# A change to a kernel

A Trainium2 kernel in raw Bass. Each change is traced through the code before it is run; then its result is given, and at the end why.

## The kernel

This version passes the check below. Parts that the changes do not touch are left out, as marked.

~~~python
import concourse.bass as bass
from concourse import mybir
# ... lines 3 to 8 stand in the diff
P = 128
C = 256
CT = C // P
NB, T = 4, 256
TOK = NB * T
TT = TOK // P
HALF = 512
NH = TOK // HALF
NCOND = 8
ROUND = 1.5 * 2.0 ** 23
# ... lines 19 to 21 left out
def half(h):
    return slice(h * HALF, (h + 1) * HALF)
def tile(i, n=P):
    return slice(i * n, (i + 1) * n)
def flat(a):
    return a.rearrange("p a b -> p (a b)")
class Steps:
    def __init__(self, nc, name):
        self.sem, self.n = nc.alloc_semaphore(name), 0
# ... lines 31 to 33 left out
class Signal:
    def __init__(self, sem, base=0):
        self.sem, self.base, self.total = sem, base, base
    def up(self, n=1):
        self.total += n
        return self.sem
    def at(self, n):
        return self.sem, self.base + n
class Kernel:
    def __init__(self, nc, d, out):
        self.nc, self.d, self.out = nc, d, out
        self.base = (nc.sbuf_base + 63) // 64 * 64
        self.signals, self.spare = {}, []
        self.v_steps, self.a_steps = Steps(nc, "vector_steps"), Steps(nc, "scalar_steps")
        self.fences = nc.alloc_semaphore("stage_fence")
        self.pairs = [nc.alloc_psum_tensor(f"bank{i}", [P, 2, 512], F32) for i in range(4)]
        self.banks = [self.pairs[i // 2][:, i % 2, :] for i in range(8)]
        b = self.buf
        self.XT, self.XC = b("residual", [P, CT, TOK]), b("conditioned", [P, CT, TOK])
        self.ident, self.identb = b("ident", [P, P]), b("identb", [P, P], BF16)
        self.ones = b("ones", [P, P])
# ... lines 55 to 60 left out
        self.low = self.base
        self.kv, self.kvg = b("side", [P, CT, TOK]), b("side_gain", [P, CT, TOK])
        self.ek, self.ekv = b("ek", [P, CT, TOK]), b("ekv", [P, CT, TOK])
        first = self.base
        self.m_cond = b("cond", [P, NB, d["cond"].shape[1]])
        self.at(first)
        self.euk = b("wkv_euk", [P, TOK])
        self.nf, self.df = b("wkv_nf", [P, TOK]), b("wkv_df", [P, TOK])
        self.nb = [b(f"wkv_nb{i}", [P, TOK]) for i in range(2)]
# ... lines 70 to 76 stand in the diff
        self.base += (size + 31) // 32 * 32
        return a
    def at(self, base):
        self.base = base
    def __getitem__(self, name):
        if name not in self.signals:
            self.signals[name] = Signal(*self.spare.pop(0)) if self.spare else Signal(self.nc.alloc_semaphore(name))
        return self.signals[name]
    def retire(self, *prefixes):
        for name in [n for n in self.signals if n.startswith(prefixes)]:
            old = self.signals.pop(name)
            self.spare.append((old.sem, old.total))
    def vcol(self, name, n=0):
        at = self.d["vec_offsets"][name] + n
        return self.vecs[:, at:at + 1]
    def eps_col(self, v):
        return self.eps[:, EPS[v]:EPS[v] + 1]
    def v_tick(self):
        return self.v_steps.tick()
    def a_tick(self):
        return self.a_steps.tick()
def fence(k, e, n, engine=True):
    if engine:
        e.drain().then_inc(k.fences, 1)
    e.wait_ge(k.fences, 4 * n)
def mm(e, out, pairs, start=True, stop=True):
    last = None
    for n, (lhs, rhs) in enumerate(pairs):
        last = e.matmul(out, lhs, rhs, start=start and n == 0, stop=stop and n == len(pairs) - 1, skip_group_check=True)
    return last
def split_pairs(ws, xs):
    return [(a, b) for w, x in zip(ws, xs) for a, b in ((w[0], x[0]), (w[0], x[1]), (w[1], x[0]))]
WKV_STEPS = 24
def wkv_vector(k, e, jobs):
    for at, (l, ct) in enumerate(jobs):
# ... lines 112 to 117 left out
        for b in range(NB):
            dec = k.decay[:, l, ct, b:b + 1]
            now, later = slice(b * T, (b + 1) * T), slice(b * T + 1, (b + 1) * T)
            for x, before, behind in ((k.ekv, k.nf, nb), (k.ek, k.df, db)):
                xs = x[:, ct, now]
                e.tensor_tensor_scan(before[:, later], xs[:, 0:T - 1], dec.to_broadcast([P, T - 1]), 0.0, ALU.add, ALU.mult).then_inc(k.v_steps.sem, 1)
                k.v_tick()
                yield
                e.tensor_tensor_scan(behind[:, now][:, ::-1], dec.to_broadcast([P, T]), xs[:, ::-1], 0.0, ALU.mult, ALU.add).then_inc(k.v_steps.sem, 1)
# ... lines 127 to 162 left out
def wkv_scalar(k, e, jobs):
    for l, ct in jobs:
# ... lines 165 to 171 left out
        e.activation(db[:, :], db[:, :], ACT.Ln).then_inc(k.a_steps.sem, 1)
        e.wait_ge(k.a_steps.sem, k.a_tick())
        e.activation(db[:, :], db[:, :], ACT.Exp, scale=-1.0).then_inc(k["wkv_inverse"].up(), 1)
        yield
def step(background, n):
    for _ in range(n):
        next(background, None)
# ... lines 179 to 181 left out
def condition_scalar(k, e, l):
    for ct in range(CT):
        e.activation(k.XC[:, ct, :], k.XT[:, ct, :], ACT.Sigmoid).then_inc(k["sigmoid"].up(), 1)
def condition_vector(k, e, l):
    e.wait_ge(*k["factor_ready"].at(2 * l + 2))
    for ct in range(CT):
        e.wait_ge(*k["sigmoid"].at(2 * l + ct + 1))
        e.tensor_tensor(k.XC[:, ct, :], k.XC[:, ct, :], k.factors[SLOT[l]][:, ct, :], ALU.mult).then_inc(k["conditioned"].up(), 1)
NORM_TILES = (2, 4, 4, 2, 2)
def squares_before(n):
    return sum(NORM_TILES[:n])
def norm_scalar(k, e, n, src, sq, rs, eps, first=None):
    tiles = NORM_TILES[n]
# ... lines 195 to 215 left out
def project_vector(k, e, bank0, done, n0=0, add=None):
# ... lines 217 to 272 left out
    e.activation(wv, wv, ACT.Exp, scale=-1.0).then_inc(k["decay_exp"].up(), 1)
# ... lines 274 to 276 left out
class Linear:
    PAIRS = [(b, t, jj) for b in range(NB) for t in range(4) for jj in range(2)]
    NPR = 3
    def __init__(self, k):
# ... lines 281 to 289 left out
        low = k.base
# ... lines 291 to 316 left out
def linear_vector(k, e):
# ... lines 318 to 329 left out
    for tt in range(TT):
        e.wait_ge(*k["l0_values"].at(tt + 1))
        e.tensor_copy(m.heads(m.v[:, tt, :]), k.banks[4 + tt % 4][:, 0:C].rearrange("p (h d) -> p h d", d=16)).then_inc(k["l0_values_out"].up(), 1)
    background = wkv_vector(k, e, [(1, 0), (1, 1)])
# ... lines 334 to 339 left out
            e.tensor_tensor(m.sm[2 * (n % m.NPR) + i][:, :], k.banks[2 * (n % m.NPR) + i][:, 0:T + P], m.decm[:, 4 * t + 2 * jj + i, :], ALU.mult).then_inc(k["l0_masked"].up(), 1)
# ... lines 341 to 353 left out
def linear_scalar(k, e):
# ... lines 355 to 369 left out
    background = wkv_scalar(k, e, [(1, 0), (1, 1)])
# ... lines 371 to 383 left out
def linear_tensor(k, e):
    m, banks = k.linear, k.banks
    e.wait_ge(*k["constants"].at(5))
    for n, part in enumerate((m.partq, m.partp)):
        e.wait_ge(*k["ternary_part"].at(n + 1))
        mm(e, banks[7 - n][:, 0:1], [(k.ones[:, :], part[:, 0:1])]).then_inc(k["ternary_sum"].up(), 1)
# ... lines 390 to 392 left out
    for n in range(16):
        base, t = (0, n // 2) if n < 8 else (2 * C, n // 2 - 4)
        if n >= 4:
            e.wait_ge(*(k["l0_qk_odd"] if n % 2 else k["l0_qk_even"]).at((n - 4) // 2 + 1))
        mm(e, banks[n % 4][:, :], [(m.wqkv[:, c, base + t * P:base + (t + 1) * P], m.sq[:, c, half(n % 2)]) for c in range(CT)]).then_inc(k["l0_qk"].up(), 1)
    for tt in range(TT):
# ... lines 399 to 404 left out
    for n in range(len(m.PAIRS) + 2):
# ... lines 406 to 417 left out
        if n >= 2:
            o = n - 2
            b, t, jj = m.PAIRS[o]
            bank = banks[6 + (o // 2) % 2]
# ... lines 422 to 434 left out
    project_tensor(k, e, m.wp, 4, m.q4, 0, k["l0_projected"])
def token_logits_tensor(k, e, w, n, done):
    for tt in range(TT):
        for c in range(CT):
            last = e.matmul(k.banks[0][:, tt * n:(tt + 1) * n], k.XC[:, c, tile(tt)], w[:, c, :], start=tt == 0 and c == 0, stop=c == CT - 1, skip_group_check=True)
    last.then_inc(done.up(), 1)
def rows_tensor(k, e, src, n, done):
    for tt in range(TT):
        last = e.transpose(k.banks[6 + tt // 4][0:n, tile(tt % 4)], src[:, tt, :], k.ident[:, :])
        if tt % 4 == 3:
            last.then_inc(done.up(), 1)
def rows_vector(k, e, n, dst, done):
    for h in range(NH):
        e.wait_ge(*done.at(h + 1))
        e.tensor_copy(dst[0:n, half(h)], k.banks[6 + h][0:n, :]).then_inc(k.v_steps.sem, 1)
        last = k.v_tick()
    return last
def pick_top(k, e, scores, taken, hot, revi, tmp, n, after):
    def bc(a):
        return a.unsqueeze(2).to_broadcast([P, TT, n])
    mx, src = tmp[:, 0, :, 0], scores
    e.wait_ge(k.v_steps.sem, after)
    if taken is not None:
        src = tmp[:, 1, :, 0:n]
        e.scalar_tensor_tensor(src, taken, -BIG, scores, ALU.mult, ALU.add).then_inc(k.v_steps.sem, 1)
        e.wait_ge(k.v_steps.sem, k.v_tick())
    e.tensor_reduce(mx, src, AX, ALU.max).then_inc(k.v_steps.sem, 1)
    e.wait_ge(k.v_steps.sem, k.v_tick())
    e.tensor_tensor(hot, src, bc(mx), ALU.is_equal).then_inc(k.v_steps.sem, 1)
    e.wait_ge(k.v_steps.sem, k.v_tick())
    e.tensor_tensor(hot, hot, revi, ALU.mult).then_inc(k.v_steps.sem, 1)
    e.wait_ge(k.v_steps.sem, k.v_tick())
    e.tensor_reduce(mx, hot, AX, ALU.max).then_inc(k.v_steps.sem, 1)
    e.wait_ge(k.v_steps.sem, k.v_tick())
    e.tensor_tensor(hot, revi, bc(mx), ALU.is_equal).then_inc(k.v_steps.sem, 1)
    return k.v_tick()
# ... lines 471 to 660 stand in the diff
    PAIRS = [(tt, t, jj) for tt in range(TT) for t in range(4) for jj in range(2)]
    def __init__(self, k):
        k.at(k.high)
        b, G = k.buf, self.W + self.NG
        self.KS = P + G
# ... lines 666 to 668 left out
        self.q4, self.k4 = b("b_q4", [P, 4, TOK]), b("b_k4", [P, 4, TOK])
        self.ks4 = b("b_ks4", [P, 4, NB * G])
        self.v, self.vs = b("b_v", [P, TT, 2 * C]), b("b_vs", [G, NB, 2 * C])
        low = k.base
# ... lines 673 to 675 left out
        self.st = b("b_st", [P, 3, 8])
# ... lines 677 to 679 left out
def banded_sync(k, e):
# ... lines 681 to 683 left out
    for b in range(NB):
        e.dma_start(m.small[:, :, b, m.W:m.W + m.NG], d["b_global"]).then_inc(k["load_b"].up(16), 16)
# ... lines 686 to 689 left out
def banded_vector(k, e):
    m, banks = k.banded, k.banks
# ... lines 692 to 694 left out
    for c in range(CT):
        e.tensor_tensor(m.xn[:, c, :], k.XC[:, c, :], m.rs[:, :], ALU.subtract).then_inc(k["b_centred"].up(), 1)
# ... lines 697 to 705 left out
    for tt in range(TT):
# ... lines 707 to 711 left out
    last = len(m.PAIRS)
    for n in range(last + 4):
        o = n - 2
        if 0 <= o < last:
# ... lines 716 to 719 left out
            e.tensor_tensor(s[:, :, :], s[:, :, :], m.st[:, 2, c:c + 2].unsqueeze(2).to_broadcast([P, 2, m.KS]), ALU.mult).then_inc(k["b_normal"].up(), 1)
# ... lines 721 to 737 left out
def banded_scalar(k, e):
    m, banks = k.banded, k.banks
# ... lines 740 to 748 left out
    for n, (dst, _, _, cols, t) in enumerate(banded_jobs(m)):
        if n % 2 == 0:
            e.wait_ge(*k["b_projected"].at(n + 1))
            e.copy(dst[:, t, cols], banks[n % 4][:, 0:cols.stop - cols.start]).then_inc(k["b_projected_even"].up(), 1)
    last = len(m.PAIRS)
    for n in range(last + 3):
        o = n - 3
        if 0 <= o < last:
            bank, p = banks[4 + o % 2], m.pt[o % m.NPT]
# ... lines 758 to 773 left out
def banded_tensor(k, e):
    m, banks = k.banded, k.banks
# ... lines 776 to 783 left out
    for n, (_, w, shared, cols, t) in enumerate(banded_jobs(m)):
# ... lines 785 to 800 left out
    last = len(m.PAIRS)
    for n in range(last + 4):
        o = n - 3
        if 0 <= o < last:
            bank, s = banks[4 + o % 2], m.s[o % m.NS]
# ... lines 806 to 824 left out
        if 0 <= o < last:
            tt, t, jj = m.PAIRS[o]
            bank, p = banks[6 + (o // 2) % 2], m.pt[o % m.NPT]
# ... lines 828 to 840 left out
class Lora:
    E, F = 8, 896
    FT = F // P
    def __init__(self, k):
        k.at(k.high)
        b, E, F, FT = k.buf, self.E, self.F, self.FT
        self.wr = b("r_wr", [P, CT, E])
        self.w1, self.w3, self.w2 = b("r_w1", [P, CT, F]), b("r_w3", [P, CT, F]), b("r_w2", [P, FT, C])
        self.b1, self.b3, self.a2, self.b2 = b("r_b1", [P, CT, F]), b("r_b3", [P, CT, F]), b("r_a2", [P, FT, C]), b("r_b2", [P, CT, C])
        self.rows = b("r_rows", [18, TOK])
        self.a1, self.a3 = b("r_a1", [P, CT, C]), b("r_a3", [P, CT, C])
        self.sel, self.selx = b("r_sel", [18, 2, P]), b("r_selx", [18, 2, CT, P])
        low = k.base
        self.revi, self.pr = b("r_revi", [P, TT, E]), b("r_pr", [P, TT, E])
        self.hot, self.tmp = b("r_hot", [P, TT, 18]), b("r_tmp", [P, 2, TT, 16])
        self.st = b("r_st", [P, 4, TT])
        k.at(low)
        after = k.base
# ... lines 859 to 884 left out
def lora_vector(k, e):
    m, banks, E = k.lora, k.banks, k.lora.E
    def bc(a, n=E):
        return a.unsqueeze(2).to_broadcast([P, TT, n])
    def settled():
        e.wait_ge(k.v_steps.sem, k.v_tick())
    pr, st, hot = m.pr[:, :, :], m.st, m.hot
# ... lines 892 to 924 left out
    for h in range(NH):
        background = wkv_vector(k, e, [(4 + h, 0), (4 + h, 1)])
# ... lines 927 to 960 left out
def lora_scalar(k, e):
    m, banks = k.lora, k.banks
# ... lines 963 to 967 left out
    for h in range(NH):
        background = wkv_scalar(k, e, [(4 + h, 0), (4 + h, 1)])
# ... lines 970 to 978 left out
        for x, (ft, i) in enumerate(units):
            n = 14 * h + x
            e.wait_ge(*k["r_up"].at(n + 1))
            before = [y for y in range(x) if units[y][1] == i]
# ... lines 983 to 990 left out
        at = {u: n for n, u in enumerate(m.order())}
# ... lines 992 to 996 left out
def lora_tensor(k, e):
    m, banks, FT = k.lora, k.banks, k.lora.FT
# ... lines 999 to 1006 left out
    at = {u: n for n, u in enumerate(units)}
# ... lines 1008 to 1059 left out
    UNITS = [(b, hd) for b in range(NB) for hd in range(4)]
# ... lines 1061 to 1068 left out
        self.mean, self.st = b("g_mean", [P, CT * (R + 1)]), b("g_st", [P, 3, 8])
        low = k.base
# ... lines 1071 to 1095 left out
    m, banks, R, D = k.grouped, k.banks, k.grouped.R, k.grouped.D
    condition_vector(k, e, 4)
    e.wait_ge(*k["load_g"].at(64))
    background = wkv_vector(k, e, [(6, 0), (6, 1), (7, 0), (7, 1)])
# ... lines 1100 to 1130 left out
        last = len(m.UNITS)
# ... lines 1132 to 1165 left out
    m, banks, R, D = k.grouped, k.banks, k.grouped.R, k.grouped.D
    condition_scalar(k, e, 4)
    background = wkv_scalar(k, e, [(6, 0), (6, 1), (7, 0), (7, 1)])
# ... lines 1169 to 1193 left out
        last = len(m.UNITS)
# ... lines 1195 to 1218 left out
    m, banks, R, D = k.grouped, k.banks, k.grouped.R, k.grouped.D
# ... lines 1220 to 1254 left out
        last = len(m.UNITS)
# ... lines 1256 to 1289 left out
    I = 704
# ... lines 1291 to 1295 left out
        b, I, IT = k.buf, self.I, self.IT
        self.w1, self.w2 = k.grouped.w1, k.grouped.w2
        self.w1t, self.w2t = b("q_w1t", [P, CT, 2 * I], BF16), b("q_w2t", [P, IT, C], BF16)
        self.s1b, self.s2b, self.st = b("q_s1b", [P, 2 * I]), b("q_s2b", [P, C]), b("q_st", [P, 4, 16])
        low = k.base
# ... lines 1301 to 1303 left out
        self.xt, self.xb = [b(f"q_x{i}", [P, C]) for i in range(2)], [b(f"q_xb{i}", [P, C], BF16) for i in range(2)]
        self.xqt = [b(f"q_xqt{i}", [P, CT, P], BF16) for i in range(2)]
        self.tmp, self.g = [b(f"q_t{i}", [P, I]) for i in range(2)], [b(f"q_g{i}", [P, 2 * I]) for i in range(2)]
# ... lines 1307 to 1325 left out
    m, banks, I = k.quantised, k.banks, k.quantised.I
    for o in range(m.OT + CT):
        up = o < m.OT
# ... lines 1329 to 1338 left out
        tt = n - 5
# ... lines 1340 to 1343 left out
        tt = n - 1
# ... lines 1345 to 1348 left out
        tt = n - 3
# ... lines 1350 to 1355 left out
        tt = n - 2
# ... lines 1357 to 1361 left out
        tt = n - 4
# ... lines 1363 to 1369 left out
    m, banks, I = k.quantised, k.banks, k.quantised.I
    pb = [banks[6][:, :].bitcast(BF16), banks[7][:, :].bitcast(BF16)]
    for o in range(m.OT + CT):
        up = o < m.OT
# ... lines 1374 to 1386 left out
        tt = n
# ... lines 1388 to 1393 left out
        tt = n - 2
# ... lines 1395 to 1404 left out
        tt = n - 4
# ... lines 1406 to 1413 left out
    m, banks, I = k.quantised, k.banks, k.quantised.I
# ... lines 1415 to 1431 left out
        tt = n - 5
# ... lines 1433 to 1440 left out
        tt = n
# ... lines 1442 to 1447 left out
        tt = n - 2
# ... lines 1449 to 1461 left out
        tt = n - 4
# ... lines 1463 to 1475 left out
class Selective:
    EI, N, ET = 512, 16, 4
# ... lines 1478 to 1492 left out
        low = k.base
        self.sq = b("s_sq", [P, CT, TOK])
        self.up = [[b(f"s_up{h}{et}", [P, 2, T + 3]) for et in range(ET)] for h in range(NH)]
# ... lines 1496 to 1506 left out
    up, n = m.up[h][et], 4 * (4 * h + et)
# ... lines 1508 to 1516 left out
    bank, rest, middle = k.banks[4 + 2 * h][0:2 * N, :], m.rest[h][:, :], m.middle[h][:, :]
# ... lines 1518 to 1532 left out
        bank = k.banks[5 - et % 2 if h else et]
# ... lines 1534 to 1551 left out
    m, banks, N, ET = k.selective, k.banks, k.selective.N, k.selective.ET
# ... lines 1553 to 1578 left out
    last = len(m.JOBS)
# ... lines 1580 to 1606 left out
    m, banks, ET = k.selective, k.banks, k.selective.ET
# ... lines 1608 to 1645 left out
    for n, (h, et, np) in enumerate(m.JOBS):
# ... lines 1647 to 1676 left out
    for n, (h, et, np) in enumerate(m.JOBS):
# ... lines 1678 to 1691 left out
    m, banks, ET, N = k.selective, k.banks, k.selective.ET, k.selective.N
# ... lines 1693 to 1701 left out
        h, et, np = m.JOBS[n]
# ... lines 1703 to 1736 left out
    last = len(m.JOBS)
# ... lines 1738 to 1782 left out
class Top4:
    E, I, K = 16, 176, 4
    Q = E * I // P
    SI = 2 * I
    SHARED = 3 * NH
    UNITS = SHARED + Q * NH
    def __init__(self, k):
        k.at(k.low)
        b, E = k.buf, self.E
        self.wr, self.srow, self.revi = b("e_wr", [P, CT, 2 * E]), b("e_row", [P, 2, E]), b("e_revi", [P, TT, E])
        self.sg, self.sd = b("e_sg", [P, CT, 2 * self.SI]), b("e_sd", [P, 3, C])
        self.rows, self.rows3 = b("e_rows", [E, TOK]), b("e_rows3", [96, TOK], BF16)
        self.lg = b("e_lg", [P, TT, 2 * E])
        self.pr, self.bi, self.hot, self.tk = [b(n, [P, TT, E]) for n in ("e_pr", "e_bi", "e_hot", "e_tk")]
        self.tmp, self.st, self.middle = b("e_tmp", [P, 2, TT, 16]), b("e_st", [P, TT]), b("e_middle", [E, TOK], BF16)
        self.wgu, self.wd = [b(f"e_wgu{j}", [P, CT, 2, P]) for j in range(4)], [b(f"e_wd{j}", [P, C]) for j in range(4)]
        self.wsp = [[b(f"e_wsp{j}{i}", [P, CT, 2, P], F32R) for i in range(2)] for j in range(2)]
        self.wdsp = [[b(f"e_wdsp{j}{i}", [P, C], F32R) for i in range(2)] for j in range(4)]
        self.xs = [b(f"e_xs{i}", [P, CT, TOK], F32R) for i in range(2)]
        self.sel, self.selb = [b(f"e_sel{j}", [96, P]) for j in range(4)], [b(f"e_selb{j}", [96, P], BF16) for j in range(2)]
# ... lines 1803 to 1830 left out
def top4_vector(k, e):
    m, banks, E = k.top4, k.banks, k.top4.E
    pr, bi, hot, tk, st = m.pr[:, :, :], m.bi[:, :, :], m.hot[:, :, :], m.tk[:, :, :], m.st
# ... lines 1834 to 1837 left out
    def settled():
        e.wait_ge(k.v_steps.sem, k.v_tick())
# ... lines 1840 to 1884 left out
    for n in range(m.UNITS + 1):
        x = n - 1 - m.SHARED
        if x >= 0:
            hi, lo = m.h[x % 4]
            e.wait_ge(*k["e_hidden_high"].at(x + 1))
            e.tensor_tensor(lo[:, :], m.s[(n - 1) % 4][:, :], hi[:, :], ALU.subtract).then_inc(k["e_hidden_low"].up(), 1)
        if n < m.UNITS:
            rows = m.shared_rows(n) if n < m.SHARED else P
# ... lines 1893 to 1916 left out
def top4_scalar(k, e):
    m, banks, E = k.top4, k.banks, k.top4.E
# ... lines 1919 to 1937 left out
    for n in range(m.UNITS + 1):
# ... lines 1939 to 1944 left out
        if n < m.UNITS:
            rows = m.shared_rows(n) if n < m.SHARED else P
# ... lines 1947 to 1965 left out
def top4_tensor(k, e):
    m, banks = k.top4, k.banks
# ... lines 1968 to 1981 left out
    for n in range(m.UNITS + 2):
        if n < m.UNITS:
            gate, up, h = banks[4 + 2 * (n % 2)], banks[5 + 2 * (n % 2)], n % 2
            if n < m.SHARED:
                if n >= 2:
                    e.wait_ge(*k["e_product"].at(n - 1))
                f, rows, x = (n // 2) * P, m.shared_rows(n), [k.XC[:, c, half(h)] for c in range(CT)]
                mm(e, gate[0:rows, :], [(m.sg[:, c, f:f + rows], x[c]) for c in range(CT)])
                mm(e, up[0:rows, :], [(m.sg[:, c, m.SI + f:m.SI + f + rows], x[c]) for c in range(CT)]).then_inc(k["e_up"].up(), 1)
            else:
# ... lines 1992 to 1996 left out
                mm(e, up[:, :], split_pairs([[p[:, c, 1, :] for p in w] for c in range(CT)], x)).then_inc(k["e_up"].up(), 1)
            spread(n + 1)
        o = n - 2
        if o >= 0:
# ... lines 2001 to 2006 left out
            for c in range(CT):
                if o < m.SHARED:
                    rows = m.shared_rows(o)
                    pairs = [(m.sd[0:rows, o // 2, tile(c)], m.s[o % 4][0:rows, :])]
                else:
                    x = o - m.SHARED
                    pairs = split_pairs([[p[:, tile(c)] for p in m.wdsp[x // 2 % 4]]], [[p[:, :] for p in m.h[x % 4]]])
                last = mm(e, banks[c * NH + h][:, :], pairs, start=o < 2, stop=o >= m.UNITS - 2)
            last.then_inc(k["e_down"].up(), 1)
def build_program(nc, d, out):
    k = Kernel(nc, d, out)
    k.linear, k.top1, k.banded, k.lora = Linear(k), Top1(k), Banded(k), Lora(k)
# ... lines 2019 to 2034 left out
    fence(k, sync, 1, engine=False)
# ... lines 2036 to 2042 left out
    fence(k, sync, 2, engine=False)
# ... lines 2044 to 2050 left out
    fence(k, sync, 3, engine=False)
# ... lines 2052 to 2058 left out
    fence(k, sync, 4, engine=False)
# ... lines 2060 to 2071 left out
    fence(k, sync, 6, engine=False)
# ... lines 2073 to 2079 left out
    fence(k, sync, 7, engine=False)
# ... lines 2081 to 2086 left out
    fence(k, sync, 8, engine=False)
    sync.dma_start(k.out, k.XT[:, :, :]).then_inc(k["stored"].up(16), 16)
    sync.wait_ge(*k["stored"].at(16))
def _constants(np):
    c = {}
    c["ident"] = np.eye(128, dtype=np.float32)
    dist = (np.arange(128)[:, None] - np.arange(256)[None, :]).astype(np.float32)
# ... lines 2094 to 2099 stand in the diff
    prev = (np.arange(32)[None, :] - 32) >= i - 31
    mask = np.full((128, 2, 176), -1e30, np.float32)
    for t in range(2):
        mask[:, t, 0:128][own] = 0.0
        if t:
            mask[:, t, 128:160][prev] = 0.0
        mask[:, t, 160:176] = 0.0
    c["b_mask"] = mask
    diag = np.where(j <= i, 0.0, -1e30).astype(np.float32)
# ... lines 2109 to 2128 left out
        for part in range(3):
# ... lines 2130 to 2132 left out
def _layout(inputs, np):
# ... lines 2134 to 2160 left out
    ofs, at = {}, 0
# ... lines 2162 to 2164 left out
    r["vecs"] = np.ascontiguousarray(np.concatenate(list(vec.values()), 1))
    def heads32(wt):
        return pad32(wt.T).T
    w = a["L0_attn_qkv_w"].T
    r["l0_qkv"] = km(np.concatenate([heads32(w[:, 0:256]), heads32(w[:, 256:512]), w[:, 512:768]], 1))
# ... lines 2170 to 2178 stand in the diff
        w = a["L1_attn_" + s].T
        r[n] = km(heads32(w) if s in ("Wq", "Wk") else pad32(w) if s == "Wo" else w)
    r["b_global"] = km(a["L1_attn_global_tokens"][0].T)
    r["r_router"] = km(a["L1_ffn_Wg"].T)
    r["r_w1"], r["r_w3"], r["r_w2"] = km(a["L1_ffn_W1"].T), km(a["L1_ffn_W3"].T), km(a["L1_ffn_W2"].T)
    r["r_a1"], r["r_a3"] = km(a["L1_ffn_A1"].reshape(256, 256).T), km(a["L1_ffn_A3"].reshape(256, 256).T)
    r["r_a2"] = km(a["L1_ffn_A2"].reshape(256, 896).T)
# ... lines 2186 to 2209 left out
    sd = a["L3_ffn_Sd"].T
# ... lines 2211 to 2227 left out
~~~

## The check

Each version is built for the chip and then run in the instruction-level simulator with its race detector on. The run must end, and the outputs must be finite and agree with the reference within bounds. A version can fail by a data race, a semaphore race, a deadlock, NaN or inf, wrong values, a read of memory that it has not written, or a refusal by the build. The simulator fills memory that was never written with NaN and refuses most reads of bytes that still belong to an earlier tile.

## Change 1, to the kernel above

~~~diff
--- before.py
+++ after.py
@@ -3,6 +3,7 @@
 F32 = mybir.dt.float32
 BF16 = mybir.dt.bfloat16
 F32R = mybir.dt.float32r
+U32 = mybir.dt.uint32
 ALU = mybir.AluOpType
 ACT = mybir.ActivationFunctionType
 AX = mybir.AxisListType.X
@@ -70,7 +71,7 @@
         self.db = [b(f"wkv_db{i}", [P, TOK]) for i in range(2)]
         self.high = self.base
     def buf(self, name, shape, dt=F32):
-        size = 4 if dt in (F32, F32R) else 2
+        size = 4 if dt in (F32, F32R, U32) else 2
         for n in shape[1:]:
             size *= n
         a = self.nc.alloc_sbuf_tensor_at(name, shape, dt, offset=self.base)
@@ -471,190 +472,291 @@
 class Top1:
     E, F = 8, 512
     FT = F // P
-    SHARED = FT * NH
-    UNITS = SHARED + E * FT * NH
+    BLOCKS = TOK // P + E - 1
+    NG, ND, NX = 3, 4, 3
     def __init__(self, k):
         k.at(k.high)
         b, E, F, FT = k.buf, self.E, self.F, self.FT
-        self.wr, self.revi, self.selm = b("m0_wr", [P, CT, E]), b("m0_revi", [P, TT, E]), b("m0_sel", [16, 9, P])
+        self.sorted = k.nc.dram_tensor("m0_sorted", [self.BLOCKS * P, C], F32).ap()
+        self.results = k.nc.dram_tensor("m0_results", [self.BLOCKS * P, C], F32).ap()
+        self.wr, self.revi = b("m0_wr", [P, CT, E]), b("m0_revi", [P, TT, E])
+        self.const = b("m0_const", [P, self.BLOCKS + 1 + 64 + P])
         self.sg, self.sd = b("m0_sg", [P, CT, 2 * F]), b("m0_sd", [P, FT, C])
-        self.xs = [b(f"m0_xs{i}", [P, CT, TOK], F32R) for i in range(2)]
-        self.mask = b("m0_mask", [P, E, TOK], BF16)
-        low = k.base
-        self.rows, self.rowsb = b("m0_rows", [16, TOK]), b("m0_rowsb", [8, TOK], BF16)
-        self.selb = b("m0_selb", [8, 8, P], BF16)
-        self.lg, self.hot, self.tmp = b("m0_lg", [P, TT, E]), b("m0_hot", [P, TT, 9]), b("m0_tmp", [P, 2, TT, 16])
-        self.xt = [b(f"m0_xt{i}", [P, HALF]) for i in range(2)]
-        k.at(low)
-        self.wgu = [b(f"m0_wgu{j}", [P, CT, 2, P]) for j in range(FT)]
-        self.wd = [b(f"m0_wd{j}", [P, C]) for j in range(FT)]
-        self.wsp = [[b(f"m0_wsp{j}{i}", [P, CT, 2, P], F32R) for i in range(2)] for j in range(2)]
-        self.wdsp = [[b(f"m0_wdsp{j}{i}", [P, C], F32R) for i in range(2)] for j in range(FT)]
+        self.lg, self.hot, self.tmp = b("m0_lg", [P, TT, E]), b("m0_hot", [P, TT, E]), b("m0_tmp", [P, 2, TT, 16])
+        self.gate, self.pos = b("m0_gate", [P, TT]), b("m0_pos", [P, TT])
+        self.tot, self.cum, self.place = [b(n, [P, E, TT]) for n in ("m0_tot", "m0_cum", "m0_place")]
+        self.tiles, self.ends, self.begin = [b(n, [P, E]) for n in ("m0_tiles", "m0_ends", "m0_begin")]
+        self.beyond, self.expert = b("m0_beyond", [P, self.BLOCKS, E]), b("m0_expert", [P, self.BLOCKS])
+        self.pos_at, self.row_at = b("m0_pos_at", [P, TT], U32), b("m0_row_at", [P, self.BLOCKS], U32)
+        self.zero = b("m0_zero", [P, C])
+        self.xtok, self.xst = b("m0_xtok", [P, TT, C]), b("m0_xst", [P, self.BLOCKS, C])
+        self.back = self.xtok
+        self.wgu = [b(f"m0_wgu{i}", [P, CT * 2 * F]) for i in range(self.NG)]
+        self.wd = [b(f"m0_wd{i}", [P, FT * C]) for i in range(self.ND)]
+        self.xs = [b(f"m0_xs{i}", [P, CT, P]) for i in range(2)]
+        self.h, self.ht = [b(f"m0_h{i}", [P, F]) for i in range(2)], [b(f"m0_ht{i}", [P, FT, P]) for i in range(2)]
+        self.o = [b(f"m0_o{i}", [P, C]) for i in range(self.NX)]
         self.s = [b(f"m0_s{i}", [P, HALF]) for i in range(4)]
-        self.h = [[b(f"m0_h{i}{j}", [P, HALF], F32R) for j in range(2)] for i in range(4)]
+    def slots(self):
+        return self.const[:, 0:self.BLOCKS]
+    def row(self):
+        return self.const[:, self.BLOCKS:self.BLOCKS + 1]
+    def resets(self):
+        return self.const[:, self.BLOCKS + 1:self.BLOCKS + 65]
+    def before(self):
+        return self.const[:, self.BLOCKS + 65:]
 def top1_sync(k, e):
     m, d = k.top1, k.d
     e.dma_start(m.wr[:, :, :], d["m0_router"]).then_inc(k["load_m0_router"].up(16), 16)
     e.dma_start(m.revi[:, :, :], d["revi8"]).then_inc(k["load_m0_router"].up(16), 16)
-    e.dma_start(m.selm[:, :, :], d["sel16"][:, 0:9, :]).then_inc(k["load_m0_router"].up(16), 16)
+    e.dma_start(m.const[:, :], d["m0_const"]).then_inc(k["load_m0_router"].up(16), 16)
     e.dma_start(m.sg[:, :, :], d["m0_shared_gu"]).then_inc(k["load_m0_shared"].up(16), 16)
     e.dma_start(m.sd[:, :, :], d["m0_shared_down"]).then_inc(k["load_m0_shared"].up(16), 16)
-    e.wait_ge(*k["m0_routed"].at(1))
-    for q in range(m.E * m.FT):
-        j = q % m.FT
-        if q >= m.FT:
-            e.wait_ge(*k["m0_weights_low"].at(2 * (q - m.FT) + 2))
-        e.dma_start(m.wgu[j][:, :, :, :], d["m0_gu"][q // m.FT, j]).then_inc(k[f"load_m0_weights{j}"].up(16), 16)
-        e.dma_start(m.wd[j][:, :], d["m0_down"][q // m.FT, j]).then_inc(k[f"load_m0_weights{j}"].up(16), 16)
+    e.wait_ge(*k["m0_zeroed"].at(1))
+    e.dma_start(m.sorted.rearrange("(s p) c -> p s c", p=P), m.zero[:, :].unsqueeze(1).to_broadcast([P, m.BLOCKS, C])).then_inc(k["m0_cleared"].up(16), 16)
+    e.wait_ge(*k["m0_scattered"].at(16 * TT))
+    for i in range(3):
+        s = slice(5 * i, 5 * i + 5)
+        e.dma_start(m.xst[:, s, :], m.sorted[5 * i * P:5 * (i + 1) * P, :].rearrange("(s p) c -> p s c", p=P)).then_inc(k[f"load_m0_x{i}"].up(16), 16)
+    for s in range(m.BLOCKS):
+        e.wait_ge(*k["m0_out"].at(s + 1))
+        e.dma_start(m.results[s * P:(s + 1) * P, :], m.o[s % m.NX][:, :]).then_inc(k[f"store_m0_{s % m.NX}"].up(16), 16)
+def top1_places(k, e):
+    m, banks, E = k.top1, k.banks, k.top1.E
+    st = k.v_steps.sem
+    def settled():
+        e.wait_ge(st, k.v_tick())
+    def by_expert(bank):
+        return bank[:, 0:TT * E].rearrange("p (t e) -> p e t", e=E)
+    def wide(a):
+        return a[:, :].unsqueeze(2).to_broadcast([P, E, TT])
+    e.wait_ge(*k["m0_ranks"].at(2))
+    e.tensor_copy(m.tot[:, :, :], by_expert(banks[7])).then_inc(st, 1)
+    settled()
+    e.tensor_tensor_scan(flat(m.cum[:, :, :]), m.resets(), flat(m.tot[:, :, :]), 0.0, ALU.mult, ALU.add).then_inc(st, 1)
+    settled()
+    e.tensor_scalar(m.tiles[:, :], m.cum[:, :, TT - 1], 1.0 / P, 127.0 / P - 0.5 + 1.0 / 256, ALU.mult, ALU.add).then_inc(st, 1)
+    e.tensor_tensor(m.place[:, :, :], m.cum[:, :, :], m.tot[:, :, :], ALU.subtract)
+    settled()
+    e.tensor_scalar(m.tiles[:, :], m.tiles[:, :], ROUND, None, ALU.add).then_inc(st, 1)
+    settled()
+    e.tensor_scalar(m.tiles[:, :], m.tiles[:, :], -ROUND, None, ALU.add).then_inc(st, 1)
+    settled()
+    e.tensor_tensor_scan(m.ends[:, :], k.ones[:, 0:E], m.tiles[:, :], 0.0, ALU.mult, ALU.add).then_inc(st, 1)
+    settled()
+    e.tensor_tensor(m.begin[:, :], m.ends[:, :], m.tiles[:, :], ALU.subtract).then_inc(st, 1)
+    settled()
+    e.scalar_tensor_tensor(m.place[:, :, :], wide(m.begin), float(P), m.place[:, :, :], ALU.mult, ALU.add).then_inc(st, 1)
+    settled()
+    e.tensor_tensor(m.place[:, :, :], m.place[:, :, :], by_expert(banks[6]), ALU.add).then_inc(st, 1)
+    settled()
+    e.tensor_tensor(m.place[:, :, :], m.place[:, :, :], m.hot[:, :, :].rearrange("p t e -> p e t"), ALU.mult).then_inc(st, 1)
+    settled()
+    e.tensor_reduce(m.pos[:, :], m.place[:, :, :].rearrange("p e t -> p t e"), AX, ALU.add).then_inc(st, 1)
+    settled()
+    e.tensor_copy(m.pos_at[:, :], m.pos[:, :]).then_inc(k["m0_places"].up(), 1)
+    e.tensor_tensor(m.beyond[:, :, :], m.slots().unsqueeze(2).to_broadcast([P, m.BLOCKS, E]),
+                    m.ends[:, :].unsqueeze(1).to_broadcast([P, m.BLOCKS, E]), ALU.is_ge).then_inc(st, 1)
+    settled()
+    e.tensor_reduce(m.expert[:, :], m.beyond[:, :, :], AX, ALU.add).then_inc(st, 1)
+    settled()
+    e.tensor_scalar(m.expert[:, :], m.expert[:, :], E - 1.0, float(P), ALU.min, ALU.mult).then_inc(st, 1)
+    settled()
+    e.tensor_scalar(m.row_at[:, :], m.expert[:, :], m.row(), None, ALU.add).then_inc(k["m0_rows"].up(), 1)
+def top1_shared_product(k, e, n):
+    s = k.top1.s[n % 4][:, :]
+    e.wait_ge(*k["m0_shared_gate"].at(n + 1))
+    e.tensor_tensor(s, s, k.banks[5 + 2 * (n % 2)][:, :], ALU.mult).then_inc(k["m0_shared_product"].up(), 1)
+def top1_shared_add(k, e, part):
+    for c in range(CT):
+        for h in range(NH):
+            o = k.XT[:, c, half(h)]
+            e.wait_ge(*k["m0_shared_down"].at(4 * part + 4))
+            e.tensor_tensor(o, o, k.banks[c * NH + h][:, :], ALU.add).then_inc(k["m0_shared_added"].up(), 1)
 def top1_vector(k, e):
     m, banks = k.top1, k.banks
     condition_vector(k, e, 1)
     e.wait_ge(*k["load_m0_router"].at(48))
     e.wait_ge(*k["m0_logits"].at(1))
-    e.tensor_copy(flat(m.lg[:, :, :]), banks[0][:, 0:TT * m.E]).then_inc(k.v_steps.sem, 1)
-    n = k.v_tick()
+    e.tensor_copy(flat(m.lg[:, :, :]), banks[0][:, 0:TT * m.E]).then_inc(k["m0_logits_out"].up(), 1)
+    e.wait_ge(*k["m0_logits_out"].at(1))
+    e.tensor_reduce(m.gate[:, :], m.lg[:, :, :], AX, ALU.max).then_inc(k["m0_best"].up(), 1)
+    n = pick_top(k, e, m.lg[:, :, :], None, m.hot[:, :, :], m.revi[:, :, :], m.tmp, m.E, k.v_steps.n)
     e.wait_ge(k.v_steps.sem, n)
-    e.tensor_reduce(m.hot[:, :, 8], m.lg[:, :, :], AX, ALU.max).then_inc(k["m0_best"].up(), 1)
-    n = pick_top(k, e, m.lg[:, :, :], None, m.hot[:, :, 0:8], m.revi[:, :, :], m.tmp, m.E, n)
-    e.wait_ge(k.v_steps.sem, n)
-    e.tensor_copy(m.selb[:, :, :], m.selm[0:8, 0:8, :]).then_inc(k["m0_hot"].up(), 1)
-    n = rows_vector(k, e, 9, m.rows, k["m0_rows_turned"])
-    e.wait_ge(k.v_steps.sem, n)
-    e.tensor_copy(m.rowsb[:, :], m.rows[0:8, :]).then_inc(k["m0_rows_ready"].up(), 1)
-    for h in range(NH):
-        e.wait_ge(*k["m0_spread"].at(16 + h + 1))
-        for c in range(CT):
-            i = h * CT + c
-            if h:
-                e.wait_ge(*k["m0_x_low"].at(c + 1))
-            e.tensor_tensor(m.xt[c][:, :], k.XC[:, c, half(h)], banks[h][:, :], ALU.mult).then_inc(k["m0_x_scaled"].up(), 1)
-        for c in range(CT):
-            e.wait_ge(*k["m0_x_high"].at(h * CT + c + 1))
-            e.tensor_tensor(m.xs[1][:, c, half(h)], m.xt[c][:, :], m.xs[0][:, c, half(h)], ALU.subtract).then_inc(k["m0_x_low"].up(), 1)
-    e.wait_ge(*k["m0_x_low"].at(4))
-    e.wait_ge(*k["m0_spread_out"].at(16))
+    e.drain().then_inc(k["m0_hot"].up(), 1)
+    top1_places(k, e)
     background = wkv_vector(k, e, [(2, 0), (2, 1), (3, 0), (3, 1)])
-    for n in range(m.UNITS + 1):
-        if n > m.SHARED:
-            x = n - 1 - m.SHARED
-            hi, lo = m.h[(n - 1) % 4]
-            e.wait_ge(*k["m0_hidden_high"].at(x + 1))
-            e.tensor_tensor(lo[:, :], m.s[(n - 1) % 4][:, :], hi[:, :], ALU.subtract).then_inc(k["m0_hidden_low"].up(), 1)
-        if n < m.UNITS:
-            s = m.s[n % 4][:, :]
-            e.wait_ge(*k["m0_gate"].at(n + 1))
-            e.tensor_tensor(s, s, banks[5 + 2 * (n % 2)][:, :], ALU.mult).then_inc(k["m0_product"].up(), 1)
-            if n >= m.SHARED:
-                x = n - m.SHARED
-                e.wait_ge(*k["m0_product"].at(n + 1))
-                e.tensor_tensor(s, s, m.mask[:, x // (m.FT * NH), half(n % 2)], ALU.mult).then_inc(k["m0_masked"].up(), 1)
-            step(background, 1 if n < 24 else 2)
+    for n in range(4):
+        top1_shared_product(k, e, n)
+        step(background, 2)
+    top1_shared_add(k, e, 0)
+    for s in range(m.BLOCKS):
+        h = m.h[s % 2][:, :]
+        e.wait_ge(*k["m0_silu"].at(s + 1))
+        e.tensor_tensor(h, h, banks[3 + 2 * (s % 2)][:, :], ALU.mult).then_inc(k["m0_product"].up(), 1)
+        step(background, 6)
+    for n in range(4, 8):
+        top1_shared_product(k, e, n)
+        step(background, 2)
+    top1_shared_add(k, e, 1)
     run_out(background)
-    e.wait_ge(*k["m0_down"].at(m.UNITS))
     for c in range(CT):
         for h in range(NH):
             o = k.XT[:, c, half(h)]
-            e.tensor_tensor(o, o, banks[c * NH + h][:, :], ALU.add)
+            e.wait_ge(*k["m0_back"].at(2 * c + h + 1))
+            e.wait_ge(*k["m0_shared_added"].at(4 + 2 * c + h + 1))
+            e.tensor_tensor(o, o, banks[4 + 2 * c + h][:, :], ALU.add)
+def top1_shared_silu(k, e, n):
+    e.wait_ge(*k["m0_shared_up"].at(n + 1))
+    if n >= 4:
+        e.wait_ge(*k["m0_shared_down"].at(n - 3))
+    e.activation(k.top1.s[n % 4][:, :], k.banks[4 + 2 * (n % 2)][:, :], ACT.Silu).then_inc(k["m0_shared_gate"].up(), 1)
 def top1_scalar(k, e):
     m, banks = k.top1, k.banks
     condition_scalar(k, e, 1)
     e.wait_ge(*k["m0_best"].at(1))
-    e.activation(m.hot[:, :, 8], m.hot[:, :, 8], ACT.Sigmoid).then_inc(k["m0_best_gate"].up(), 1)
-    for i in range(16):
-        e.wait_ge(*k["m0_spread"].at(i + 1))
-        e.copy(m.mask[:, i // 2, half(i % 2)], banks[i % 4][:, :]).then_inc(k["m0_spread_out"].up(), 1)
-    for i in range(4):
-        h, c = i // 2, i % 2
-        e.wait_ge(*k["m0_x_scaled"].at(i + 1))
-        e.copy(m.xs[0][:, c, half(h)], m.xt[c][:, :]).then_inc(k["m0_x_high"].up(), 1)
-    e.wait_ge(*k["m0_x_low"].at(4))
-    top1_split(k, e, 0)
+    e.activation(m.gate[:, :], m.gate[:, :], ACT.Sigmoid).then_inc(k.a_steps.sem, 1)
+    e.wait_ge(k.a_steps.sem, k.a_tick())
+    for tt in range(TT):
+        e.wait_ge(*k["m0_turned"].at(tt + 1))
+        e.activation(m.xtok[:, tt, :], banks[1 + tt // 2][:, tt % 2 * C:(tt % 2 + 1) * C], ACT.Copy, scale=m.gate[:, tt:tt + 1]).then_inc(k["m0_x_ready"].up(), 1)
     background = wkv_scalar(k, e, [(2, 0), (2, 1), (3, 0), (3, 1)])
-    for n in range(m.UNITS + 1):
-        if n > m.SHARED:
-            x = n - 1 - m.SHARED
-            e.wait_ge(*k["m0_masked"].at(x + 1))
-            if x >= 4:
-                e.wait_ge(*k["m0_down"].at(n - 4))
-            e.copy(m.h[(n - 1) % 4][0][:, :], m.s[(n - 1) % 4][:, :]).then_inc(k["m0_hidden_high"].up(), 1)
-        if n < m.UNITS:
-            e.wait_ge(*k["m0_up"].at(n + 1))
-            if n >= 4:
-                o = n - 4
-                if o < m.SHARED:
-                    e.wait_ge(*k["m0_down"].at(o + 1))
-                else:
-                    e.wait_ge(*k["m0_hidden_low"].at(o - m.SHARED + 1))
-            e.activation(m.s[n % 4][:, :], banks[4 + 2 * (n % 2)][:, :], ACT.Silu).then_inc(k["m0_gate"].up(), 1)
-            if n >= m.SHARED and n % 2 == 0 and n + 2 < m.UNITS:
-                top1_split(k, e, (n - m.SHARED) // 2 + 1)
-            step(background, 1 if n < 24 else 2)
+    for n in range(4):
+        top1_shared_silu(k, e, n)
+        step(background, 2)
+    def x_out(s):
+        e.wait_ge(*k["m0_x_turned"].at(s + 1))
+        if s >= 2:
+            e.wait_ge(*k["m0_up"].at(s - 1))
+        e.copy(flat(m.xs[s % 2][:, :, :]), banks[0][:, 0:C]).then_inc(k["m0_xs"].up(), 1)
+    x_out(0)
+    for s in range(m.BLOCKS + 2):
+        if s < m.BLOCKS:
+            e.wait_ge(*k["m0_up"].at(s + 1))
+            if s >= 2:
+                e.wait_ge(*k["m0_h_turned"].at(s - 1))
+            e.activation(m.h[s % 2][:, :], banks[2 + 2 * (s % 2)][:, :], ACT.Silu).then_inc(k["m0_silu"].up(), 1)
+        o = s - 2
+        if o >= 0:
+            i = o % m.NX
+            e.wait_ge(*k["m0_down"].at(o + 1))
+            if o >= m.NX:
+                e.wait_ge(*k[f"store_m0_{i}"].at(16 * (o // m.NX)))
+            e.copy(m.o[i][:, :], banks[6 + o % 2][:, 0:C]).then_inc(k["m0_out"].up(), 1)
+        o = s - 1
+        if 0 <= o < m.BLOCKS:
+            e.wait_ge(*k["m0_h_turned"].at(o + 1))
+            if o >= 2:
+                e.wait_ge(*k["m0_down"].at(o - 1))
+            e.copy(flat(m.ht[o % 2][:, :, :]), banks[1][:, :]).then_inc(k["m0_ht"].up(), 1)
+        if s + 1 < m.BLOCKS:
+            x_out(s + 1)
+        if s < m.BLOCKS:
+            step(background, 6)
+    for n in range(4, 8):
+        top1_shared_silu(k, e, n)
+        step(background, 2)
     run_out(background)
-def top1_split(k, e, q):
-    m, j = k.top1, q % k.top1.FT
-    e.wait_ge(*k[f"load_m0_weights{j}"].at(32 * (q // m.FT + 1)))
-    if q >= 2:
-        e.wait_ge(*k["m0_up"].at(m.SHARED + 2 * (q - 2) + 2))
-    e.copy(m.wsp[q % 2][0][:, :, :, :], m.wgu[j][:, :, :, :]).then_inc(k["m0_weights_high"].up(), 1)
-    if q >= m.FT:
-        e.wait_ge(*k["m0_down"].at(m.SHARED + 2 * (q - m.FT) + 2))
-    e.copy(m.wdsp[j][0][:, :], m.wd[j][:, :]).then_inc(k["m0_weights_high"].up(), 1)
 def top1_pool(k, e):
-    m = k.top1
-    for q in range(m.E * m.FT):
-        j = q % m.FT
-        e.wait_ge(*k["m0_weights_high"].at(2 * q + 1))
-        e.tensor_tensor(m.wsp[q % 2][1][:, :, :, :], m.wgu[j][:, :, :, :], m.wsp[q % 2][0][:, :, :, :], ALU.subtract).then_inc(k["m0_weights_low"].up(), 1)
-        e.wait_ge(*k["m0_weights_high"].at(2 * q + 2))
-        e.tensor_tensor(m.wdsp[j][1][:, :], m.wd[j][:, :], m.wdsp[j][0][:, :], ALU.subtract).then_inc(k["m0_weights_low"].up(), 1)
+    m, d = k.top1, k.d
+    e.memset(m.zero[:, :], 0.0).then_inc(k["m0_zeroed"].up(), 1)
+    e.wait_ge(*k["m0_cleared"].at(16))
+    e.wait_ge(*k["m0_places"].at(1))
+    e.wait_ge(*k["m0_x_ready"].at(TT))
+    for tt in range(TT):
+        e.indirect_dma_start(m.sorted, bass.IndirectOffsetOnAxis(ap=m.pos_at[:, tt:tt + 1], axis=0), m.xtok[:, tt, :], None).then_inc(k["m0_scattered"].up(16), 16)
+    e.wait_ge(*k["m0_rows"].at(1))
+    for s in range(m.BLOCKS):
+        at = bass.IndirectOffsetOnAxis(ap=m.row_at[:, s:s + 1], axis=0)
+        if s >= m.NG:
+            e.wait_ge(*k["m0_up"].at(s - m.NG + 1))
+        e.indirect_dma_start(m.wgu[s % m.NG][:, :], None, d["m0_gu"], at).then_inc(k[f"load_m0_up{s % m.NG}"].up(16), 16)
+        if s >= m.ND:
+            e.wait_ge(*k["m0_down"].at(s - m.ND + 1))
+        e.indirect_dma_start(m.wd[s % m.ND][:, :], None, d["m0_down"], at).then_inc(k[f"load_m0_down{s % m.ND}"].up(16), 16)
+    for i in range(m.NX):
+        e.wait_ge(*k[f"store_m0_{i}"].at(16 * (m.BLOCKS // m.NX)))
+    for tt in range(TT):
+        e.indirect_dma_start(m.back[:, tt, :], None, m.results, bass.IndirectOffsetOnAxis(ap=m.pos_at[:, tt:tt + 1], axis=0)).then_inc(k["m0_fetched"].up(16), 16)
 def top1_tensor(k, e):
-    m, banks = k.top1, k.banks
+    m, banks, F = k.top1, k.banks, k.top1.F
     e.wait_ge(*k["load_m0_router"].at(48))
     e.wait_ge(*k["conditioned"].at(4))
     token_logits_tensor(k, e, m.wr, m.E, k["m0_logits"])
+    for tt in range(TT):
+        for c in range(CT):
+            last = e.transpose(banks[1 + tt // 2][:, tt % 2 * C + c * P:tt % 2 * C + (c + 1) * P], k.XC[:, c, tile(tt)], k.ident[:, :])
+        last.then_inc(k["m0_turned"].up(), 1)
     e.wait_ge(*k["m0_hot"].at(1))
-    e.wait_ge(*k["m0_best_gate"].at(1))
-    rows_tensor(k, e, m.hot, 9, k["m0_rows_turned"])
-    e.wait_ge(*k["m0_rows_ready"].at(1))
-    for i in range(18):
-        n, h = i // 2, i % 2
-        if i >= 4:
-            e.wait_ge(*k["m0_spread_out"].at(i - 3))
-        pair = (m.selb[:, n, :], m.rowsb[:, half(h)]) if n < 8 else (m.selm[0:9, n, :], m.rows[0:9, half(h)])
-        mm(e, banks[i % 4][:, :], [pair]).then_inc(k["m0_spread"].up(), 1)
-    e.wait_ge(*k["m0_x_low"].at(4))
-    e.drain().then_inc(k["m0_routed"].up(), 1)
+    for bank, w in ((banks[6], m.before()), (banks[7], k.ones[:, :])):
+        mm(e, bank[:, 0:TT * m.E], [(w, flat(m.hot[:, :, :]))]).then_inc(k["m0_ranks"].up(), 1)
     e.wait_ge(*k["load_m0_shared"].at(32))
-    for n in range(m.UNITS + 2):
-        if n < m.UNITS:
-            gate, up, h = banks[4 + 2 * (n % 2)], banks[5 + 2 * (n % 2)], n % 2
-            if n >= 2:
-                e.wait_ge(*k["m0_product"].at(n - 1))
-            if n < m.SHARED:
-                f, x = n // 2, [k.XC[:, c, half(h)] for c in range(CT)]
-                mm(e, gate[:, :], [(m.sg[:, c, tile(f)], x[c]) for c in range(CT)])
-                mm(e, up[:, :], [(m.sg[:, c, m.F + f * P:m.F + (f + 1) * P], x[c]) for c in range(CT)]).then_inc(k["m0_up"].up(), 1)
+    e.wait_ge(*k["m0_x_ready"].at(TT))
+    def shared(n, last):
+        if n < last:
+            if n % 4 < 2:
+                if n % 2:
+                    e.wait_ge(*k["m0_places"].at(1))
             else:
-                q = (n - m.SHARED) // 2
-                e.wait_ge(*k["m0_weights_low"].at(2 * q + 1))
-                w, x = m.wsp[q % 2], [[p[:, c, half(h)] for p in m.xs] for c in range(CT)]
-                mm(e, gate[:, :], split_pairs([[p[:, c, 0, :] for p in w] for c in range(CT)], x))
-                mm(e, up[:, :], split_pairs([[p[:, c, 1, :] for p in w] for c in range(CT)], x)).then_inc(k["m0_up"].up(), 1)
+                e.wait_ge(*k["m0_shared_product"].at(n - 1))
+            f, x = n // 2, [k.XC[:, c, half(n % 2)] for c in range(CT)]
+            mm(e, banks[4 + 2 * (n % 2)][:, :], [(m.sg[:, c, tile(f)], x[c]) for c in range(CT)])
+            mm(e, banks[5 + 2 * (n % 2)][:, :], [(m.sg[:, c, F + f * P:F + (f + 1) * P], x[c]) for c in range(CT)]).then_inc(k["m0_shared_up"].up(), 1)
         o = n - 2
+        if o >= last - 4:
+            e.wait_ge(*k["m0_shared_product"].at(o + 1))
+            for c in range(CT):
+                done = mm(e, banks[c * NH + o % 2][:, :], [(m.sd[:, o // 2, tile(c)], m.s[o % 4][:, :])], start=o % 4 < 2, stop=o % 4 >= 2)
+            done.then_inc(k["m0_shared_down"].up(), 1)
+    for n in range(6):
+        shared(n, 4)
+    def turn_x(s):
+        e.wait_ge(*k[f"load_m0_x{s // 5}"].at(16))
+        if s:
+            e.wait_ge(*k["m0_xs"].at(s))
+        for c in range(CT):
+            last = e.transpose(banks[0][:, tile(c)], m.xst[:, s, tile(c)], k.ident[:, :])
+        last.then_inc(k["m0_x_turned"].up(), 1)
+    e.wait_ge(*k["m0_shared_added"].at(4))
+    turn_x(0)
+    for s in range(m.BLOCKS + 2):
+        if s < m.BLOCKS:
+            w = m.wgu[s % m.NG]
+            e.wait_ge(*k[f"load_m0_up{s % m.NG}"].at(16 * (s // m.NG + 1)))
+            e.wait_ge(*k["m0_xs"].at(s + 1))
+            if s >= 2:
+                e.wait_ge(*k["m0_product"].at(s - 1))
+            for i in range(2):
+                last = mm(e, banks[2 + 2 * (s % 2) + i][:, :], [(m.xs[s % 2][:, c, :], w[:, (2 * c + i) * F:(2 * c + i + 1) * F]) for c in range(CT)])
+            last.then_inc(k["m0_up"].up(), 1)
+        o = s - 2
         if o >= 0:
-            h = o % 2
-            if o < m.SHARED:
-                e.wait_ge(*k["m0_product"].at(o + 1))
-            else:
-                e.wait_ge(*k["m0_hidden_low"].at(o - m.SHARED + 1))
-                e.wait_ge(*k["m0_weights_low"].at(2 * ((o - m.SHARED) // 2) + 2))
-            for c in range(CT):
-                if o < m.SHARED:
-                    pairs = [(m.sd[:, o // 2, tile(c)], m.s[o % 4][:, :])]
-                else:
-                    pairs = split_pairs([[p[:, tile(c)] for p in m.wdsp[(o - m.SHARED) // 2 % m.FT]]], [[p[:, :] for p in m.h[o % 4]]])
-                last = mm(e, banks[c * NH + h][:, :], pairs, start=o < 2, stop=o >= m.UNITS - 2)
-            last.then_inc(k["m0_down"].up(), 1)
+            e.wait_ge(*k[f"load_m0_down{o % m.ND}"].at(16 * (o // m.ND + 1)))
+            e.wait_ge(*k["m0_ht"].at(o + 1))
+            if o >= 2:
+                e.wait_ge(*k["m0_out"].at(o - 1))
+            mm(e, banks[6 + o % 2][:, 0:C], [(m.ht[o % 2][:, j, :], m.wd[o % m.ND][:, tile(j, C)]) for j in range(m.FT)]).then_inc(k["m0_down"].up(), 1)
+        o = s - 1
+        if 0 <= o < m.BLOCKS:
+            e.wait_ge(*k["m0_product"].at(o + 1))
+            if o:
+                e.wait_ge(*k["m0_ht"].at(o))
+            for j in range(m.FT):
+                last = e.transpose(banks[1][:, tile(j)], m.h[o % 2][:, tile(j)], k.ident[:, :])
+            last.then_inc(k["m0_h_turned"].up(), 1)
+        if s + 1 < m.BLOCKS:
+            turn_x(s + 1)
+    e.wait_ge(*k["m0_ht"].at(m.BLOCKS))
+    e.wait_ge(*k["m0_out"].at(m.BLOCKS))
+    for n in range(4, 10):
+        shared(n, 8)
+    e.wait_ge(*k["m0_fetched"].at(16 * TT))
+    e.wait_ge(*k["m0_shared_product"].at(8))
+    for c in range(CT):
+        for h in range(NH):
+            for x in range(4):
+                last = e.transpose(banks[4 + 2 * c + h][:, tile(x)], m.back[:, 4 * h + x, tile(c)], k.ident[:, :])
+            last.then_inc(k["m0_back"].up(), 1)
 class Banded:
     NG, W = 16, 32
     NS, NPT = 5, 3
@@ -2094,6 +2196,10 @@
     c["dist"] = np.concatenate([dist, dist[:, 0:128]], 1)
     for n in (8, 16):
         c[f"revi{n}"] = np.broadcast_to((n - np.arange(n)).astype(np.float32), (128, 8, n)).copy()
+    late = np.ones((8, 8), np.float32)
+    late[:, 0] = 0.0
+    c["m0_const"] = np.concatenate([np.broadcast_to(np.arange(15, dtype=np.float32), (128, 15)), np.arange(128, dtype=np.float32)[:, None],
+                                    np.broadcast_to(late.reshape(64), (128, 64)), np.triu(np.ones((128, 128), np.float32), 1)], 1)
     c["sel16"] = np.broadcast_to(np.eye(16, dtype=np.float32)[:, :, None], (16, 16, 128)).copy()
     i, j = np.arange(128)[:, None], np.arange(128)[None, :]
     own = (j <= i) & (j >= i - 31)
@@ -2170,9 +2276,8 @@
     r["l0_proj"] = km(pad32(a["L0_attn_proj_w"].T))
     r["l0_s"] = a["L0_attn_s"]
     r["m0_router"] = km(a["L0_ffn_router_w"].T)
-    gu = a["L0_ffn_w_gate_up"].reshape(8, 2, 128, 2, 4, 128)
-    r["m0_gu"] = np.ascontiguousarray(gu.transpose(0, 4, 2, 1, 3, 5))
-    r["m0_down"] = np.ascontiguousarray(a["L0_ffn_w_down"].reshape(8, 4, 128, 256))
+    r["m0_gu"] = np.ascontiguousarray(a["L0_ffn_w_gate_up"].reshape(8, 2, 128, 1024).transpose(0, 2, 1, 3)).reshape(1024, 2048)
+    r["m0_down"] = np.ascontiguousarray(a["L0_ffn_w_down"].reshape(8, 4, 128, 256).transpose(0, 2, 1, 3)).reshape(1024, 1024)
     r["m0_shared_gu"] = km(a["L0_ffn_shared_gate_up"])
     r["m0_shared_down"] = km(a["L0_ffn_shared_down"])
     for n, s in (("b_wq", "Wq"), ("b_wk", "Wk"), ("b_wv", "Wv"), ("b_wo", "Wo")):
~~~

### Trace

1. Inventory in diff order.
- `U32` is added, and `buf` sizes it at 4 bytes.
- `Top1.__init__` drops masks and high/low splits. It adds DRAM `m0_sorted` and `m0_results`, `m0_const`, routing tables, `xtok` (aliased as `back`), `xst`, 3 `wgu`, 4 `wd`, `xs`, `h`, `ht`, 3 `o`.
- `top1_sync` clears, reloads and stores blocks.
- `top1_places` computes token positions from banks 6 and 7.
- `top1_vector`, `top1_scalar`, `top1_pool` and `top1_tensor` are rewritten around 15 blocks of 128 sorted tokens.
- `_constants` adds `m0_const`; `_layout` reshapes `m0_gu` and `m0_down`.

2. Space. New bytes per partition:
- `wr`, `revi`, `const`, `sg`, `sd` make 13440.
- The small routing tiles bring 16544, and `zero` 17568.
- `xtok` and `xst` bring 41120; `wgu` 65696; `wd` 82080.
- `xs`, `h`, `ht` bring 92320; `o` 95392; `s` 103584.

The old layout: 4928 + 12288 + 16384 + 16384 + 12288 + 8192 + 8192 + 8192 + 16384 = 103232. Growth is 352 bytes. The base is partly left out, so the whole total cannot be formed.

3. Do the positions come out right? `tiles` is c/128 + 0.9921875 − 0.5 + 0.0039. For c=0 that is 0.496, rounding to 0; c=1 gives 0.504, to 1; c=128 gives 1.496, to 1. This is a ceiling. The sum is at most 8+7 = 15 = `BLOCKS`. `resets` is zero at t=0 of each expert, so `cum` restarts. `np.triu(...,1)` as stationary operand counts strictly earlier tokens. `place` is begin·128 + earlier tiles + rank, masked by `hot`: unique rows below 1920. `const` is 15+1+64+128 = 208 columns on both sides.

4. `e.tensor_tensor(m.place..., ALU.subtract)` has no increment. Can its later reader see it stale? The reader follows several `settled()` waits on increments of later Vector instructions, such as the `ROUND` addition. The Trainium skill's PSUM page calls the VectorE queue strict FIFO, so the awaited later completions come after it. It closes.

5. DRAM buffers. `m0_cleared` at 16 precedes the scatters. The reload waits `m0_scattered` at 128, the full count of eight. Could the scatters collide among themselves? Their rows are distinct by step 3. `back` overwrites `xtok` only after the three `store_m0_` counts reach 80, and those stores follow the sync wait for all scatters. Each store semaphore has one store in flight, because `m.o[i]` is refilled only after `16 * (o // m.NX)`.

6. Weight rings. `load_m0_up0` for s=3 is issued after `m0_up` 1, whose matmul waited 16. `load_m0_down0` for s=4 waits `m0_down` 1. At s=14 the counts are 80 for up slot 2 and 64 for down slot 2. No wait is met by two different loads.

7. New transposes: does every PSUM reader keep off a bank still being written? The tensor lines are `e.transpose(banks[1 + tt // 2][:, tt % 2 * C + c * P:...], ...)` and, inside the `tt` loop, `last.then_inc(k["m0_turned"].up(), 1)`. Run by hand:
- tt=0 writes bank 1 columns 0–255, then `m0_turned` is 1.
- tt=1 writes bank 1 columns 256–511, then 2.
- tt=2 moves to bank 2 columns 0–255; tt=3 takes its other half.
- tt=7 ends in bank 4 columns 256–511, count 8.

The scalar side is `e.wait_ge(*k["m0_turned"].at(tt + 1))`, then `e.activation(m.xtok[:, tt, :], banks[1 + tt // 2]...)`. At tt=0 it needs only 1, and reads bank 1 columns 0–255. The tensor engine may then be writing bank 1 columns 256–511, on the same 128 partitions.

8. Does another wait separate them? Scalar has first waited `m0_best` at 1 and its own `a_steps` count. `m0_best` depends on `m0_logits`, which the tensor engine raises before the first transpose. It therefore orders nothing after tt=0. The tensor queue has no wait between tt=0 and tt=7; its next is `m0_hot`. So the read for even tt and the writes for tt+1 are unordered, in all four banks. The byte ranges are disjoint, but the Trainium skill's PSUM page says disjoint columns of one bank and quadrant still collide between TensorE writes and ScalarE reads, and asks for guarding by bank and quadrant. In time the vector copy, reduction and Sigmoid delay the scalar, so overlap may not occur on the likely schedule; ordering is still absent.

9. Remaining banks in the first shared part. n=0 uses banks 4 and 5 after `m0_x_ready` 8. n=1 uses 6 and 7 after `m0_places`, by which time both rank banks are read. Down products in banks 0–3 start after the logits and copies are consumed. Accumulation runs o=0 then 2 in banks 0 and 2, and o=1 then 3 in banks 1 and 3, opened by `o % 4 < 2` and closed by `o % 4 >= 2`.

10. Block loop.
- s=0: up in banks 2, 3, silu, product; x for block 1 in bank 0.
- s=2: up waits `m0_product` 1; down of block 0 waits `m0_ht` 1, raised in scalar trip 1.
- s=14: up waits product 13.
- s=16: down of block 14 waits `m0_out` 13, raised in scalar trip 14.

Scalar silu at s=2 waits `m0_h_turned` 1, from tensor trip 1. Bank 1 is signalled only after four transposes and bank 0 after two, so both respect whole-bank handover. No cycle appears in the printed waits; the background's inner waits are left out.

11. Tail. Second shared part waits `m0_ht` 15 and `m0_out` 15. `m0_back` is raised once per bank, after four transposes, in banks 4–7 following `m0_shared_product` 8. The final add waits `m0_shared_added` too, so XT is updated in order.

12. Layout: `m0_gu` row e·128+p holds (c, 1024), matching `(2 * c + i) * F`; `m0_down` row holds (j, 256), matching `tile(j, C)`. `row_at` is expert·128 + partition, at most 1023. Values agree.

13. Weighing. Arithmetic, rings and block order close. Step 7 stays open: half-bank signalling leaves TensorE writes and ScalarE reads of banks 1–4 unordered. A detector that works per PSUM bank should report it early, before block work. A byte-level or purely timed view could let it through, so the forecast is a likely but not certain race.

Verdict before the run: it fails with a data race (chance of passing: 36 in 100).

### Result

The version failed with a data race.

~~~text
PsumBankConflict: PSUM bank conflict (core 0): Activation READ(bank0) and the earlier PE WRITE(bank0) both use PSUM bank 1, partitions 0-31, and nothing orders them: the earlier instruction is PE instruction #362 and engine Activation is only synchronized with PE instructions through #360.
Prior Instruction I-1416 :  PE Matmult out=[dt.float32@bank0_set+896:[[1024, 128], [1, 128]]] in=[dt.float32@ident_51_set:[[128, 128], [1, 128]], dt.float32@conditioned_50_set+1152:[[2048, 128], [1, 128]]] start_tensor_calc=True stop_tensor_calc=True is_transpose=True tile_size=(128, 128) tile_position=(0, 0)  update:S[l0_masked]++1
Current Instruction I-2133 : ACT Activation wait:S[l0_masked]>=65 out=[dt.float32@m0_xtok_113_set:[[2048, 128], [1, 256]]] in=[dt.float32@bank0_set+512:[[1024, 128], [1, 256]], 0, dt.float32@m0_gate_100_set:[[8, 128], [1, 1]], 0] func=ActivationFunctionType.Copy  update:S[l0_projected]++1
~~~

## Why change 1 failed

Another version passed the same check. Against the failing version:

~~~diff
--- before.py
+++ after.py
@@ -44,7 +44,7 @@
     def __init__(self, nc, d, out):
         self.nc, self.d, self.out = nc, d, out
         self.base = (nc.sbuf_base + 63) // 64 * 64
-        self.signals, self.spare = {}, []
+        self.signals, self.spare, self.kept = {}, [], set()
         self.v_steps, self.a_steps = Steps(nc, "vector_steps"), Steps(nc, "scalar_steps")
         self.fences = nc.alloc_semaphore("stage_fence")
         self.pairs = [nc.alloc_psum_tensor(f"bank{i}", [P, 2, 512], F32) for i in range(4)]
@@ -83,8 +83,12 @@
         if name not in self.signals:
             self.signals[name] = Signal(*self.spare.pop(0)) if self.spare else Signal(self.nc.alloc_semaphore(name))
         return self.signals[name]
+    def software(self, *names):
+        for name in names:
+            self.signals[name] = Signal(self.nc.alloc_semaphore(name))
+            self.kept.add(name)
     def retire(self, *prefixes):
-        for name in [n for n in self.signals if n.startswith(prefixes)]:
+        for name in [n for n in self.signals if n.startswith(prefixes) and n not in self.kept]:
             old = self.signals.pop(name)
             self.spare.append((old.sem, old.total))
     def vcol(self, name, n=0):
@@ -477,6 +481,7 @@
     def __init__(self, k):
         k.at(k.high)
         b, E, F, FT = k.buf, self.E, self.F, self.FT
+        k.software("m0_scattered", "m0_fetched", *[f"load_m0_up{i}" for i in range(self.NG)], *[f"load_m0_down{i}" for i in range(self.ND)])
         self.sorted = k.nc.dram_tensor("m0_sorted", [self.BLOCKS * P, C], F32).ap()
         self.results = k.nc.dram_tensor("m0_results", [self.BLOCKS * P, C], F32).ap()
         self.wr, self.revi = b("m0_wr", [P, CT, E]), b("m0_revi", [P, TT, E])
@@ -618,7 +623,7 @@
     e.activation(m.gate[:, :], m.gate[:, :], ACT.Sigmoid).then_inc(k.a_steps.sem, 1)
     e.wait_ge(k.a_steps.sem, k.a_tick())
     for tt in range(TT):
-        e.wait_ge(*k["m0_turned"].at(tt + 1))
+        e.wait_ge(*k["m0_turned"].at(tt // 2 * 2 + 2))
         e.activation(m.xtok[:, tt, :], banks[1 + tt // 2][:, tt % 2 * C:(tt % 2 + 1) * C], ACT.Copy, scale=m.gate[:, tt:tt + 1]).then_inc(k["m0_x_ready"].up(), 1)
     background = wkv_scalar(k, e, [(2, 0), (2, 1), (3, 0), (3, 1)])
     for n in range(4):
~~~

The deciding rule is in the message and in the Trainium skill's PSUM page: accesses by two engines to one bank and 32-partition quadrant must be ordered, even on disjoint columns.

`top1_tensor` puts the transposes of two token tiles in each bank, `banks[1 + tt // 2]`, but raises `m0_turned` after every tt. `top1_scalar` waits `m0_turned` at `tt + 1`. For tt=0 the printed wait is `>=65`, which means one increment over a base of 64 on a reused semaphore. That orders PE through #360. The Activation then reads `bank0_set+512`, 256 columns wide, which is the first half of bank 1.

The write is I-1416, PE #362, at `bank0_set+896`. Since 896 − 512 = 384, it covers columns 384 to 511. Its input at 1152 = 1024 + 128 is c=1 and tile 1, so it is the last transpose of tt=1. The `m0_best` chain gives only an older order, back to the logits.

The repair waits `tt // 2 * 2 + 2`, giving 2, 2, 4, 4, 6, 6, 8, 8. Each bank is read only after both its token tiles are written. This is a cure, since it adds the missing order. The other lines that differ keep the semaphores of the indirect DMAs out of reuse; `m0_turned` is not among their names, so they add no order between these two instructions.

On a chip, overlap raises `PSUM_COLLISION` and the read mostly returns wrong data. Whether the slower Activation chain would in fact overlap was not run.

The trace in hindsight. Steps 7 and 8 decided it: half-bank signalling, then the check that `m0_best` and the tensor queue add no later order. The result settles the doubt in step 13 whether the detector works per bank rather than per byte: it reported disjoint columns, and at the first read, tt=0, as that step expected. Step 8's remark that overlap "may not occur on the likely schedule" is a timing guess that this report does not test. Step 2 left the whole space total open and step 10 the background's inner waits, both because of left-out lines. The trace named no second fault.

To carry over. When a change packs several tiles into one PSUM bank and signals each one, check that the reader on another engine waits for the last write to that bank, not only for the columns it reads.
